# A change to a kernel

A Trainium2 kernel in raw Bass. Each change is traced through the code before it is run; then its result is given, and at the end why.

## The inputs

The reference program's inputs, by name, type and shape:

~~~text
x: float32 [4, 512, 256]
ctx_1024: float32 [4, 512, 256]
g_xattn: float32 [1]
g_ffn: float32 [1]
L0_xattn_Wq: float32 [256, 256]
L0_xattn_bq: float32 [256]
L0_xattn_Wk: float32 [256, 256]
L0_xattn_bk: float32 [256]
L0_xattn_Wv: float32 [256, 256]
L0_xattn_bv: float32 [256]
L0_xattn_Wo: float32 [256, 256]
L0_xattn_bo: float32 [256]
L0_ffn_w_router: float32 [256, 8]
L0_ffn_fc1_w: float32 [8, 256, 512]
L0_ffn_fc2_w: float32 [8, 256, 256]
L0_ffn_gate_w: float32 [256, 512]
L0_ffn_up_w: float32 [256, 512]
L0_ffn_down_w: float32 [512, 256]
~~~

## The kernel

This version passes the check below. Parts that the changes do not touch are left out, as marked.

~~~python
from contextlib import ExitStack
import concourse.bass as bass
from concourse import mybir
P = 128
ALU = mybir.AluOpType
ACT = mybir.ActivationFunctionType
AX = mybir.AxisListType
F32 = mybir.dt.float32
F32R = mybir.dt.float32r
U32 = mybir.dt.uint32
I32 = mybir.dt.int32
def flamingo_layer(nc, x, ctxT, g_xattn, g_ffn, WqT, bq, WkT, bk, WvT, bv, WoT, bo,
                   w_router, fc1_w, fc2_w, gate_w, up_w, down_w, out):
    B, S, D = x.shape
    H = 16
    DK = D // H
    T = B * S
    NT = T // P
    TB = S // P
    DC = D // P
# ... lines 21 to 25 left out
    G = 4
    NG = H // G
    GROUPS = B * NG
    TERMS = 3
    Q_PART = [0, 1, 0]
    K_PART = [0, 0, 1]
    UNIT = 2 * TERMS
    HALF = P // 2
    KS = TERMS * DK
    KM = KS + 2
    VW = 2 * DK
    VS = DK + 1
# ... lines 38 to 50 left out
    q_scr = nc.dram_tensor("q_parts", (B, 2, D, S), F32, kind="Internal").ap()
    k_scr = nc.dram_tensor("k_parts", (B, 2, D, S), F32, kind="Internal").ap()
    TURNED = GROUPS - 2
    r_scr = nc.dram_tensor("o_scales", (TURNED, G, S), F32, kind="Internal").ap()
# ... lines 55 to 60 left out
    with ExitStack() as stack:
        def sb(name, shape, dt=F32):
            return stack.enter_context(nc.sbuf_tensor(name, shape, dt))
        def sem(name):
            return stack.enter_context(nc.semaphore(name))
        def sems(name, n):
            return [sem(f"{name}{i}") for i in range(n)]
        ident = sb("ident", [P, P])
        before = sb("before", [P, P])
        ones = sb("ones", [P, P])
        W = {n: sb(f"w_{n}", [P, DC, D]) for n in "qkvo"}
# ... lines 72 to 92 left out
        minus_half = sb("minus_half", [P, NT])
        with nc.sbuf_tensor("QK", [P, 8192], F32R) as QK:
            pass
        R1 = sb("R1", [P, 8192])
        R2 = sb("R2", [P, 8192])
        R3 = sb("R3", [P, 8192])
        R4 = sb("R4", [P, NT * VROW + 1024])
        PS = stack.enter_context(nc.psum_tensor("PS", [P, 8, 512], F32))
        fc1 = R3[:, :].rearrange("p (c e n) -> p c e n", c=DC, e=E)
        XN = R2[:, 0:2048].rearrange("p (s t d) -> p s t d", s=2, t=TB)
        XNT = R2[:, 2048:4096].rearrange("p (s c n) -> p s c n", s=2, c=DC)
        CT = R2[:, 4096:6144].rearrange("p (s c n) -> p s c n", s=2, c=DC)
        QP = R3[:, 4096:8192].rearrange("p (j a n) -> p j a n", j=4, a=2)
        QS = [QK[:, 1024 * g:1024 * (g + 1)].rearrange("p (h n) -> p h n", h=2) for g in range(NG)]
        KST = [QK[:, 4096 + 1024 * g:4096 + 1024 * (g + 1)].rearrange("p (h n) -> p h n", h=2) for g in range(NG)]
        PT = R2[:, :].rearrange("p (k h n) -> p k h n", k=TB, h=G)
        VA = R4[:, 0:NT * VROW].rearrange("p (t w) -> p t w", t=NT)
        PART = [R3[:, 2560 + 512 * n:2560 + 512 * (n + 1)] for n in range(TB - 1)]
        OT = [R4[:, NT * VROW + 512 * i:NT * VROW + 512 * (i + 1)] for i in range(2)]
        nmax = sb("nmax", [P, 2, G * TB])
        nmax_parts = sb("nmax_parts", [P, 2, 2, G * TB])
        mturned = sb("mturned", [P, 2, 2 * G * TB])
        mparts = sb("mparts", [2 * G * TB, 2, P])
# ... lines 116 to 122 stand in the diff
        H2T = R1[:, 0:4096].rearrange("p (c n) -> p c n", c=DC)
        SG = R2[:, 4096:5120].rearrange("p (s n) -> p s n", s=2)
        HS = R1[:, 4096:8192].rearrange("p (s c n) -> p s c n", s=2, c=IC)
        XG = R4[:, 3072:3072 + UN * DT].rearrange("p (s d) -> p s d", s=UN)
        XGT = R4[:, 768:1536].rearrange("p (s d) -> p s d", s=UN)
        HE = R4[:, 1536:2304].rearrange("p (s d) -> p s d", s=UN)
        HET = R4[:, 2304:3072].rearrange("p (s d) -> p s d", s=UN)
        SE = R2[:, 5120:5888].rearrange("p (s d) -> p s d", s=UN)
        YE = R2[:, 5888:6656].rearrange("p (s d) -> p s d", s=UN)
        FU1 = R2[:, 0:4096].rearrange("p (g c n) -> p g c n", g=UP, c=DC)
        FU2 = R1[:, 4096:6144].rearrange("p (g c n) -> p g c n", g=UP, c=IE // P)
        GA = R3[:, :].rearrange("p (t k d) -> p t k d", t=NT, k=2)
        LG = sb("LG", [P, NT, E])
        mx8 = sb("mx8", [P, NT, 8])
        ix8 = sb("ix8", [P, NT, 8], U32)
        ixf = sb("ixf", [P, NT, 2])
        io8 = sb("io8", [P, E])
        io16 = sb("io16", [P, NT])
        io40 = sb("io40", [P, WHOLE])
        unit_at = sb("unit_at", [P, MIXED])
        unit_io = sb("unit_io", [1, 2, UP * MIXED])
        io4 = sb("io4", [P, UP])
        ecap = sb("ecap", [P, E])
# ... lines 146 to 175 left out
        w_in = {n: sem(f"w_in_{n}") for n in ("q", "k", "v", "o", "router", "shared", "fc1", "fc2", "bias", "small")}
        x_in = sems("x_in", B)
        ct_in = sems("ct_in", 2)
        const_ready, consts, units_io = sem("const_ready"), sem("consts"), sem("units_io")
        fu1_dve, fu1_act, fu2_dve, fu2_act = (sem(n) for n in ("fu1_dve", "fu1_act", "fu2_dve", "fu2_act"))
        scaled = sem("scaled")
        ln_stats, ln_mv, ln_ve, ln_rstd = sem("ln_stats"), sem("ln_mv"), sem("ln_ve"), sem("ln_rstd")
        xn_ready, xt_done, xnt_ready = sem("xn_ready"), sem("xt_done"), sem("xnt_ready")
        qk_done, v_done = sem("qk_done"), sem("v_done")
        wq_scaled = sem("wq_scaled")
        high_ready, low_ready, full_ready = sem("high_ready"), sem("low_ready"), sem("full_ready")
        qp_out = sems("qp_out", 4)
        va_ready = sem("va_ready")
        bv_ready, bvo_done, bo_scaled = sem("bv_ready"), sem("bvo_done"), sem("bo_scaled")
        va_ones = sem("va_ones")
        ld_group = sems("ld_group", NG)
        kones = sem("kones")
        smax_done, max_ready = sems("smax_done", 2), sem("max_ready")
        high_max, split_ready, turned_max, m_ready = sem("high_max"), sem("split_ready"), sem("turned_max"), sem("m_ready")
        m_in = sems("m_in", 2)
        summed = sem("summed")
        st_done, exp_done, pv_done, sums_out = sems("st_done", 2), sem("exp_done"), sem("pv_done"), sem("sums_out")
# ... lines 198 to 204 stand in the diff
        tg_bo_ready, x_biased = sem("tg_bo_ready"), sem("x_biased")
        h2_ready, h2_t, lg_done, lg_ready = (sem(n) for n in ("h2_ready", "h2_t", "lg_done", "lg_ready"))
        dve_route, chosen, ranked, placed = sem("dve_route"), sem("chosen"), sem("ranked"), sem("placed")
        counted, table_ready, gap_ready, exp_sc = sem("counted"), sem("table_ready"), sem("gap_ready"), sem("exp_sc")
        tokens_in, token_of, dest_ready, combined = (sem(n) for n in ("tokens_in", "token_of", "dest_ready", "combined"))
        zero_ready, zero_out, padded, scattered = sem("zero_ready"), sem("zero_out"), sem("padded"), sem("scattered")
        gu_done, silu_ready, hs_ready, down_done, base_ready = (sem(n) for n in ("gu_done", "silu_ready", "hs_ready", "down_done", "base_ready"))
        xg_in = sems("xg_in", UN)
        xg_t, xgt_ready, h1_done, se_ready, he_ready, he1 = (sem(n) for n in ("xg_t", "xgt_ready", "h1_done", "se_ready", "he_ready", "he1"))
        he_t, het_ready, y_done, y_ready = (sem(n) for n in ("he_t", "het_ready", "y_done", "y_ready"))
        y_out = sems("y_out", UN)
        ga_in = sems("ga_in", B)
        tile_ready, out_done = sem("tile_ready"), sem("out_done")
        block = stack.enter_context(nc.Block())
        def wait(eng, s, n):
            if not isinstance(n, int) or n > 0:
                eng.wait_ge(s, n)
        def mixed(j):
            return j in MIXED_AT
        def rows_in(j):
            return sum(16 * UP if mixed(i) else 16 for i in range(j % UN, j + 1, UN))
        def table_column(j):
# ... lines 227 to 229 left out
        STEPS = GROUPS * TB
# ... lines 231 to 250 left out
        def ring_bank(*name):
            return (TURN_OF[name] + 2) % 4
        def pairs_at(i, kt):
            first = EARLY + TB * (TB * i + kt)
            return [n for n in range(first, first + TB, 2) if n < GROUPS * G * TB]
        BE = B - 2
        COMBINED = ((0, 0, 0, 8), (2, 2, 2, 2))
        TAIL = TB * GROUPS - 6
# ... lines 259 to 287 left out
        def ctt(b, c):
            n = DC * b + c
            return CTX[:, n, :] if n < TURNED // 2 else CTT
        def times(i):
            return 16 * (i // 2 + 1)
        def pack_heads(queue, i, heads, done):
            for j in heads:
                at = G * DK * (i % 2) + DK * j
                queue.dma_start(CTX[at:at + DK, i // 2, :], OT[i % 2][P // G * j:P // G * j + DK, :]).then_inc(done[i % 2], 16)
        @block.sync
        def _(sp):
            sp.dma_start(CT[:, 0, :, :], ctxT[:, 0:S].rearrange("(c p) n -> p c n", p=P)).then_inc(ct_in[0], 16)
            sp.dma_start(W["k"][:, :, :], WkT.rearrange("(c p) n -> p c n", p=P)).then_inc(w_in["k"], 16)
            sp.dma_start(W["q"][:, :, :], WqT.rearrange("(c p) n -> p c n", p=P)).then_inc(w_in["q"], 16)
            sp.dma_start(CT[:, 1, :, :], ctxT[:, S:2 * S].rearrange("(c p) n -> p c n", p=P)).then_inc(ct_in[1], 16)
# ... lines 303 to 310 left out
            sp.dma_start(W["o"][:, :, :], WoT.rearrange("(c p) n -> p c n", p=P)).then_inc(w_in["o"], 16)
# ... lines 312 to 320 left out
            def load_group(i, pieces=range(UNIT)):
                b, g = divmod(i, NG)
                if i >= NG:
                    for r in range(2):
                        sp.wait_ge(st_done[r], G // 2 * TB * (i - NG + 1))
                else:
                    sp.wait_ge(kones, g + 1)
                rows = slice(g * G * DK, (g + 1) * G * DK)
                for piece in pieces:
                    t, r = divmod(piece, 2)
                    at = slice(HALF * r + t * DK, HALF * r + (t + 1) * DK)
                    sp.dma_start(QS[g][at, :, :].bitcast(F32),
                                 q_scr[b, Q_PART[t], rows, :].rearrange("(h r d) n -> r d h n", r=2, d=DK)[r])\
                      .then_inc(ld_group[g], 16)
                    sp.dma_start(KST[g][at, :, :].bitcast(F32),
                                 k_scr[b, K_PART[t], rows, :].rearrange("(h r d) n -> r d h n", r=2, d=DK)[r])\
                      .then_inc(ld_group[g], 16)
            def load_max(i):
                sp.wait_ge(m_ready, TB * (i + 1))
                for part in range(2):
                    sp.dma_start(QS[i % NG][KS + part:P:HALF, :, :].bitcast(F32).rearrange("p h n -> p (h n)"),
                                 mparts[G * TB * part:G * TB * (part + 1), i % 2, :]).then_inc(m_in[i % 2], 16)
            def load_sums(i):
                sp.wait_ge(summed, (TB - 1) * (i + 1))
                sp.dma_start(DENS[:, i % 2, :], OT[i % 2][DK:P:P // G, :].rearrange("j (q n) -> j q n", n=G * TB)).then_inc(den_in[i % 2], 16)
            def store_scale(i):
                sp.wait_ge(scale_ready, i + 1)
                sp.dma_start(r_scr[i].rearrange("j (q n) -> (j q) n", n=G * TB), SCALE[:, i % 2, :]).then_inc(scale_out[i % 2], 16)
            def load_scale(i):
# ... lines 350 to 358 stand in the diff
                    sp.dma_start(fc1[:, c, e, :], fc1_w[e, c * P:(c + 1) * P, :].rearrange("e p n -> p e n"))\
                      .then_inc(w_in["fc1"], 16)
                for c in range(IE // P):
                    sp.dma_start(fc2[:, c, e, :], fc2_w[e, c * P:(c + 1) * P, :].rearrange("e p n -> p e n"))\
                      .then_inc(w_in["fc2"], 16)
            EXPERTS_AT = {GROUPS - NG: (0,), GROUPS - 2: (1, 2)}
            store_parts(0)
            parts_stored(0)
            load_group(0)
            store_parts(1)
            load_group(1)
            store_parts(2)
            load_group(2, range(0, 4))
            load_max(0)
            load_group(2, range(4, UNIT))
            load_group(3)
            store_parts(3)
            for i in range(GROUPS):
                if i and (i + 3) % NG == 0 and i + 3 < GROUPS:
                    parts_stored((i + 3) // NG)
# ... lines 379 to 387 stand in the diff
                    store_scale(i - 2)
                if 0 <= i - 3 < TURNED:
                    load_scale(i - 3)
                if i == GROUPS - NG + 1:
                    for t_, src in ((wgate, gate_w), (wup, up_w), (wdown, down_w)):
                        sp.dma_start(t_[:, :, :], src.rearrange("(c p) n -> p c n", p=P)).then_inc(w_in["shared"], 16)
                    sp.wait_ge(wr_zero, 1)
                    sp.dma_start(wr[:, :, 0:E], w_router.rearrange("(c p) n -> p c n", p=P)).then_inc(w_in["router"], 16)
                if i == 4:
                    parts_stored(B - 1)
                for e in EXPERTS_AT.get(i, ()):
                    load_expert(e)
                if i == GROUPS - 1:
                    sp.wait_ge(zero_ready, 3)
                    sp.dma_start(slot_x[E * CAP:ROWS, :].rearrange("(n p) d -> p n d", p=P),
                                 ZERO[:, :].unsqueeze(1).to_broadcast([P, SPARE, DT])).then_inc(zero_out, 16)
            load_scale(TURNED - 1)
            for e in range(3, E):
                if e == 5:
                    sp.wait_ge(summed, (TB - 1) * GROUPS)
                load_expert(e)
            pad_row = [sp.alloc_register(f"pad_row_{e}") for e in range(E)]
            load_row = [sp.alloc_register(f"load_row_{u}") for u in range(UN)]
# ... lines 411 to 448 left out
            for b in range(B):
                sp.dma_start(GA[:, b * TB:(b + 1) * TB, :, :].rearrange("p t k d -> p t (k d)"),
                             token_y[2 * b * S:2 * (b + 1) * S, :].rearrange("(t p k) d -> p t (k d)", p=P, k=2))\
# ... lines 452 to 462 left out
        def _(pool):
# ... lines 464 to 514 left out
                for k in range(TB):
                    at = slice(32 * k, 32 * (k + 1))
                    nc.gpsimd.tensor_copy(mparts[:, i % 2, at], mturned[at, i % 2, :]).then_inc(m_ready, 1)
                pool.wait_ge(m_ready, TB * (i + 1))
            pool.wait_ge(kones, NG)
            pool.wait_ge(w_in["small"], 64)
            for c in range(DC):
                nc.gpsimd.tensor_scalar(bv_wide[:, c, :], ones[:, :], bv_col[:, c:c + 1], None, ALU.mult).then_inc(bv_ready, 1)
            pool.wait_ge(bv_ready, DC)
            pool.wait_ge(scaled, 3)
            nc.gpsimd.tensor_scalar(tg_bo[:, :], bo_row[:, :], tg[:, 0:1], None, ALU.mult).then_inc(bo_scaled, 1)
            pool.wait_ge(bo_scaled, 1)
            def rest_of_parts(b, j):
                pool.wait_ge(full_ready, 4 * (b - 2) + j + 1)
                pool.wait_ge(low_ready, 4 * b + j)
                nc.gpsimd.tensor_tensor(QP[:, j, 1, :], QP[:, j, 1, :], QP[:, j, 0, :], ALU.subtract).then_inc(low_ready, 1)
            def rstd_second(b):
                pool.wait_ge(ln_ve, B + b + 1)
                sl = slice(b * TB, (b + 1) * TB)
                nc.gpsimd.tensor_tensor(rstd[:, sl], var_eps[:, sl], minus_half[:, sl], ALU.pow).then_inc(ln_rstd, 1)
                pool.wait_ge(wo_done, 2 * (b + 1))
                nc.gpsimd.iota(CH[:, sl, D], [[2 * P, TB]], base=2 * P * TB * b, channel_multiplier=2,
                               allow_small_or_imprecise_dtypes=True).then_inc(tokens_in, 1)
# ... lines 538 to 545 stand in the diff
                for t in (b * TB + n for n in tiles):
                    for k in range(2):
                        nc.gpsimd.indirect_dma_start(slot_x, bass.IndirectOffsetOnAxis(ap=pos[:, t, k:k + 1], axis=0),
                                                     CH[:, t, :], None).then_inc(scattered, 16)
            nc.gpsimd.memset(taken[:, E:E + 1], 0.0).then_inc(units_io, 1)
            nc.gpsimd.iota(io4[:, :], [[UR, UP]], base=0, channel_multiplier=0,
                           allow_small_or_imprecise_dtypes=True).then_inc(units_io, 1)
            for g in range(UP):
                pool.wait_ge(units_io, 2 + g)
                nc.gpsimd.iota(unit_at[UR * g:UR * (g + 1), :], [[UP, MIXED]], base=g, channel_multiplier=0,
                               allow_small_or_imprecise_dtypes=True).then_inc(units_io, 1)
            pool.wait_ge(units_io, 2 + UP)
            nc.gpsimd.iota(unit_io[:, 0, :], [[1, UP * MIXED]], base=0, channel_multiplier=0,
                           allow_small_or_imprecise_dtypes=True).then_inc(units_io, 1)
            nc.gpsimd.iota(unit_io[:, 1, :], [[UR, UP * MIXED]], base=0, channel_multiplier=0,
                           allow_small_or_imprecise_dtypes=True).then_inc(units_io, 1)
            pool.wait_ge(units_io, 4 + UP)
            for b in (2, 3):
                for j in range(4):
                    if b == 3 and j == 1:
                        split_max(0)
                        pool.wait_ge(low_ready, 4 * b + j)
                        max_rows(0)
                    rest_of_parts(b, j)
            pool.wait_ge(xn_ready, NT)
            pool.wait_ge(tg_bo_ready, 1)
            def bias_x(tiles):
                for t in tiles:
                    nc.gpsimd.tensor_tensor(X[:, t, :], X[:, t, :], tg_bo[:, :], ALU.add).then_inc(x_biased, 1)
            def pack_out(i):
                pool.wait_ge(summed, (TB - 1) * (i + 1))
                pack_heads(pool, i, (0, 1, 2, 3), ctx_in)
            def add_part(i, kt):
                pool.wait_ge(sums_out, TB * i + kt + 1)
                pool.wait_ge(summed, (TB - 1) * i + kt - 1)
                nc.gpsimd.tensor_tensor(OT[i % 2], OT[i % 2], PART[kt - 1], ALU.add).then_inc(summed, 1)
            for i in range(TURNED + 1):
                if i:
                    add_part(i - 1, 3)
                split_max(i + 1)
                max_rows(i + 1)
                if i:
# ... lines 588 to 598 stand in the diff
            scale_context(TURNED // 2 - 2)
            add_part(TURNED, 2)
            add_part(TURNED, 3)
            rstd_second(1)
            scale_context(TURNED // 2 - 1)
            add_part(TURNED + 1, 1)
            add_part(TURNED + 1, 2)
            add_part(TURNED + 1, 3)
            scatter(0, (0,))
            rstd_second(2)
            scatter(0, (1, 2, 3))
            scatter(1, (0, 1))
            rstd_second(3)
            scatter(1, (2, 3))
            for b in range(2, B):
                scatter(b)
            for j in range(SLOTS):
                pool.wait_ge(dest_ready, j + 1)
                pool.wait_ge(y_ready, j + 1)
                nc.gpsimd.indirect_dma_start(token_y, bass.IndirectOffsetOnAxis(ap=dest[:, j:j + 1], axis=0),
                                             YE[:, j % UN, :], None).then_inc(y_out[j % UN], 16)
        @block.scalar
        def _(act):
            act.dma_start(W["v"][:, :, :], WvT.rearrange("(c p) n -> p c n", p=P)).then_inc(w_in["v"], 16)
# ... lines 623 to 625 left out
            def v_copy(b, at_bank, h):
                act.wait_ge(v_done, 2 * b + h + 1)
                at = slice(b * TB + 2 * h, b * TB + 2 * h + 2)
                nc.scalar.copy(VA[:, at, 0:H * VS].rearrange("p t (h w) -> p t h w", w=VS)[:, :, :, 0:DK],
                               at_bank.rearrange("p (t h w) -> p t h w", t=2, w=DK)).then_inc(va_ready, 1)
            act.wait_ge(va_ones, 1)
            v_copy(0, PS[:, v_bank(0, 0), :], 0)
            v_copy(0, PS[:, v_bank(0, 1), :], 1)
# ... lines 634 to 638 left out
            for c in range(DC):
                nc.scalar.activation(W["q"][:, c, :], W["q"][:, c, :], ACT.Copy, scale=0.25).then_inc(wq_scaled, 1)
            def xnt_copy(b):
                if b >= 2:
                    act.wait_ge(qk_done, 4 * (b - 1))
# ... lines 644 to 648 left out
            def first_part(b, j):
                act.wait_ge(qk_done, 4 * b + j + 1)
# ... lines 651 to 657 left out
            def load_context(b):
                act.wait_ge(v_done, 2 * (b - 1))
                act.dma_start(CT[:, b % 2, :, :], ctxT[:, b * S:(b + 1) * S].rearrange("(c p) n -> p c n", p=P)).then_inc(ct_in[b % 2], 16)
            for b in range(B):
                if b == 2:
                    for h in range(2):
                        v_copy(b, PS[:, v_bank(b, h), :], h)
# ... lines 665 to 670 left out
                if b == 0:
                    xnt_copy(0)
                    v_copy(1, PS[:, v_bank(1, 0), :], 0)
                if 0 < b < B - 1:
                    xnt_copy(b + 1)
                first_part(b, 2)
                first_part(b, 3)
                if b == 0:
                    xnt_copy(1)
                if b == 0:
                    v_copy(1, PS[:, v_bank(1, 1), :], 1)
            def sums_copy(n):
                i, kt = divmod(n, TB)
                act.wait_ge(pv_done, n + 1)
                if kt == 0 and 2 <= i < TURNED + 2:
                    act.wait_ge(ctx_in[i % 2], G * times(i - 2))
                    act.wait_ge(den_in[i % 2], times(i - 2))
                if kt and i:
                    act.wait_ge(summed, (TB - 1) * (i - 1) + kt)
                nc.scalar.copy(PART[kt - 1] if kt else OT[i % 2], PS[:, ring_bank("sums", n), :]).then_inc(sums_out, 1)
            def h2t_first(b):
                act.wait_ge(h2_t, 2 * b + 1)
                nc.scalar.copy(H2T[:, 0, b * S:(b + 1) * S], PS[:, bank("h2_t", b, 0), :]).then_inc(h2t_ready[0], 1)
# ... lines 694 to 699 stand in the diff
                        if i == 0 and kt == 2 and j == 2:
                            act.wait_ge(v_done, 2 * B)
                        nc.scalar.activation(PT[:, kt, j, :], PS[:, ring_bank("score", TB * i + kt, j), :], ACT.Exp).then_inc(exp_done, 1)
# ... lines 703 to 710 stand in the diff
            def silu(b, c):
                n = IC * b + c
                act.wait_ge(gu_done, n + 1)
                if n >= 2:
                    act.wait_ge(hs_ready, n - 1)
                nc.scalar.activation(SG[:, n % 2, :], PS[:, gu_bank(n, 0), :], ACT.Silu).then_inc(silu_ready, 1)
            silu(0, 0)
            silu(0, 1)
            h2t_first(2)
            silu(0, 2)
            silu(0, 3)
            h2t_first(3)
            for b in range(1, BE):
                for c in range(IC):
                    silu(b, c)
                if b == 1:
                    act.wait_ge(gap_ready, 1)
                    nc.scalar.activation(sc[:, 1, :], sc[:, 0, :], ACT.Exp).then_inc(exp_sc, 1)
            act.wait_ge(xg_t, 1)
            nc.scalar.copy(XGT[:, 0, :], PS[:, 0, 0:D]).then_inc(xgt_ready, 1)
            def hidden_copy(j, u):
                act.wait_ge(he_t, j + 1)
# ... lines 733 to 749 left out
            for j in range(SLOTS):
                u = j % UN
                act.wait_ge(h1_done, j + 1)
                wait(act, he_ready, j - UN + 1)
# ... lines 754 to 770 left out
        def _(dve):
# ... lines 772 to 780 left out
            def normalise(b, n0, dst, ready):
                dve.wait_ge(ln_rstd, n0 + b + 1)
                for t in range(TB):
                    tt = b * TB + t
                    nc.vector.tensor_scalar(dst(t), X[:, tt, :], mv[:, tt, 0:1], rstd[:, tt:tt + 1],
                                            ALU.subtract, ALU.mult).then_inc(ready, 1)
# ... lines 787 to 835 left out
            def scale_of(i):
# ... lines 837 to 839 left out
                nc.vector.reciprocal(SCALE[:, i % 2, :], DENS[:, i % 2, :]).then_inc(scale_ready, 1)
            def denominators(i):
# ... lines 842 to 845 left out
                nc.vector.reciprocal(rden[:, i % 2, :, :], o[:, :, :, DK]).then_inc(rden_ready, 1)
            def head_out(i):
                dve.wait_ge(rden_ready, i - TURNED + 1)
                o = PS[:, 7, :].rearrange("p (q h w) -> p q h w", q=TB, h=G)
                nc.vector.tensor_tensor(
                    LAST[:, :, (i - TURNED) * G * DK:(i - TURNED + 1) * G * DK].rearrange("p q (h w) -> p q h w", h=G),
                    o[:, :, :, 0:DK], rden[:, i % 2, :, :].unsqueeze(3).to_broadcast([P, TB, G, DK]),
                    ALU.mult).then_inc(ctx_ready, 1)
            def bias_row():
                dve.wait_ge(bo_scaled, 1)
                dve.wait_ge(bvo_done, 1)
                nc.vector.scalar_tensor_tensor(out=tg_bo[:, :], in0=PS[:, 3, 0:D], scalar=tg[:, 0:1], in1=tg_bo[:, :],
                                               op0=ALU.mult, op1=ALU.add).then_inc(tg_bo_ready, 1)
# ... lines 859 to 861 left out
            def residual(b, halves=(0, 1)):
                dve.wait_ge(x_biased, TB * (b + 1))
                for h in halves:
                    dve.wait_ge(wo_done, 2 * b + h + 1)
                    tt = slice(b * TB + 2 * h, b * TB + 2 * h + 2)
                    nc.vector.scalar_tensor_tensor(out=X[:, tt, :], in0=PS[:, bank("wo", b, h), :].rearrange("p (t d) -> p t d", t=2),
                                                   scalar=tg[:, 0:1], in1=X[:, tt, :], op0=ALU.mult, op1=ALU.add)\
# ... lines 869 to 872 left out
            def h2t_second(b):
                dve.wait_ge(h2_t, 2 * b + 2)
                for r in range(2):
                    dve.wait_ge(st_done[r], G // 2 * TB * (GROUPS - 1 + b // 2))
                nc.vector.tensor_copy(H2T[:, 1, b * S:(b + 1) * S], PS[:, bank("h2_t", b, 1), :]).then_inc(h2t_ready[1], 1)
# ... lines 878 to 887 left out
            def hidden(b, c):
# ... lines 889 to 892 left out
                nc.vector.tensor_tensor(HS[:, b % 2, c, :], SG[:, n % 2, :], PS[:, gu_bank(n, 1), :], ALU.mult)\
                    .then_inc(hs_ready, 1)
            def shared_out(b, h):
                dve.wait_ge(down_done, 2 * b + h + 1)
                tt = slice(b * TB + 2 * h, b * TB + 2 * h + 2)
                nc.vector.scalar_tensor_tensor(out=X[:, tt, :], in0=PS[:, 6 + h, :].rearrange("p (t d) -> p t d", t=2),
                                               scalar=tg[:, 1:2], in1=X[:, tt, :], op0=ALU.mult, op1=ALU.add)\
                    .then_inc(base_ready, 1)
            def shared_tile(t):
                dve.wait_ge(down_done, 2 * (B - 1) + t + 1)
                nc.vector.scalar_tensor_tensor(out=X[:, NT - TB + t, :], in0=PS[:, down_bank(B - 1, t), 0:D],
                                               scalar=tg[:, 1:2], in1=X[:, NT - TB + t, :], op0=ALU.mult, op1=ALU.add)\
# ... lines 905 to 915 left out
            def choose(b):
# ... lines 917 to 923 left out
                step(nc.vector.tensor_tensor(OH[:, sl, :, :], io8[:, :].unsqueeze(1).unsqueeze(1).to_broadcast([P, TB, 2, E]),
                                             ixf[:, sl, :].unsqueeze(3).to_broadcast([P, TB, 2, E]), ALU.is_equal))
# ... lines 926 to 933 left out
            def place(b):
                sl = slice(b * TB, (b + 1) * TB)
                dve.wait_ge(ranked, b + 1)
                step(nc.vector.tensor_tensor(RK[:, :, :], PS[:, bank("rank", b), 0:TB * E].rearrange("p (t e) -> p t e", t=TB),
                                             ecap[:, :].unsqueeze(1).to_broadcast([P, TB, E]), ALU.add))
                step(nc.vector.tensor_tensor(PM[:, sl, :, :], OH[:, sl, :, :],
                                             RK[:, :, :].unsqueeze(2).to_broadcast([P, TB, 2, E]), ALU.mult))
# ... lines 941 to 943 left out
            def tabulate():
                dve.wait_ge(counted, 1)
                total = PS[:, bank("count", 0), 0:E]
                step(nc.vector.tensor_tensor(cnt_gt[:, :, :], total.unsqueeze(2).to_broadcast([P, E, NT]),
                                             io16[:, :].unsqueeze(1).to_broadcast([P, E, NT]), ALU.is_ge))
                nc.vector.tensor_tensor(pad[:, :], PS[0:1, bank("count", 0), 0:E], ecap[0:1, :], ALU.add).then_inc(table_ready, 1)
                step(nc.vector.tensor_reduce(tl[:, 0, :], cnt_gt[:, :, :], AX.X, ALU.add))
                many([nc.vector.scalar_tensor_tensor(out=rest_of[:, :], in0=tl[:, 0, :], scalar=-float(P), in1=total,
                                                     op0=ALU.mult, op1=ALU.add),
                      nc.vector.tensor_scalar(hop[:, 0, :], tl[0:1, 0, :], -float(P), float(CAP), ALU.mult, ALU.add)])
                summed(tl)
                step(nc.vector.tensor_tensor(ge[:, 0, 0:WHOLE, :], io40[:, :].unsqueeze(2).to_broadcast([P, WHOLE, E]),
                                             tl[:, 3, :].unsqueeze(1).to_broadcast([P, WHOLE, E]), ALU.is_ge))
                many([nc.vector.tensor_tensor(ge[0:1, 1, 0:WHOLE, :], ge[0:1, 0, 0:WHOLE, :],
                                              hop[:, 0, :].unsqueeze(1).to_broadcast([1, WHOLE, E]), ALU.mult),
                      nc.vector.tensor_reduce(eidf[:, 0:WHOLE], ge[:, 0, 0:WHOLE, :], AX.X, ALU.add)])
                step(nc.vector.tensor_reduce(rowf[:, 0:WHOLE], ge[0:1, 1, 0:WHOLE, :], AX.X, ALU.add))
                nc.vector.scalar_tensor_tensor(out=row[:, :], in0=io40[0:1, :], scalar=float(P), in1=rowf[:, 0:WHOLE],
                                               op0=ALU.mult, op1=ALU.add).then_inc(table_ready, 1)
# ... lines 963 to 967 left out
            def tabulate_units():
                dve.wait_ge(units_io, 4 + UP)
                dve.wait_ge(table_ready, 3)
                many([nc.vector.tensor_tensor(rest_gt[:, :, :], rest_of[:, :].unsqueeze(2).to_broadcast([P, E, UP]),
                                              io4[:, :].unsqueeze(1).to_broadcast([P, E, UP]), ALU.is_gt),
                      nc.vector.tensor_scalar(capped[:, :], tl[:, 3, :], float(WHOLE), float(P), ALU.min, ALU.mult)])
# ... lines 974 to 976 left out
                step(nc.vector.scalar_tensor_tensor(out=un[:, 2, :], in0=tl[:, 0, :], scalar=float(UP), in1=un[:, 1, :],
                                                    op0=ALU.mult, op1=ALU.add))
                step(nc.vector.scalar_tensor_tensor(out=un[:, 0, :], in0=taken[:, 0:E], scalar=-1.0 / UR, in1=un[:, 2, :],
                                                    op0=ALU.mult, op1=ALU.add))
                many([nc.vector.tensor_scalar(hop[:, 1, :], un[0:1, 0, :], -float(UR), float(CAP), ALU.mult, ALU.add),
# ... lines 982 to 984 left out
                many([nc.vector.tensor_tensor(gem[:, :, :], unit_at[:, :].unsqueeze(2).to_broadcast([P, MIXED, E]),
                                              un[:, 3, :].unsqueeze(1).to_broadcast([P, MIXED, E]), ALU.is_ge),
                      nc.vector.tensor_tensor(ge[0:1, 0, :, :], unit_io[:, 0, :].unsqueeze(2).to_broadcast([1, UP * MIXED, E]),
                                              un[0:1, 3, :].unsqueeze(1).to_broadcast([1, UP * MIXED, E]), ALU.is_ge)])
                many([nc.vector.tensor_reduce(eidf[:, WHOLE:SLOTS], gem[:, :, :], AX.X, ALU.add),
                      nc.vector.tensor_reduce(ueidf[:, :], ge[0:1, 0, :, :], AX.X, ALU.add),
                      nc.vector.tensor_tensor(ge[0:1, 1, :, :], ge[0:1, 0, :, :],
                                              hop[:, 0, :].unsqueeze(1).to_broadcast([1, UP * MIXED, E]), ALU.mult)])
# ... lines 993 to 1030 left out
            for i in range(GROUPS):
                for kt in range(TB):
                    pairs = pairs_at(i, kt)
                    for h in range(2):
                        for n in pairs[h:h + 1]:
                            two_max(n)
                        if kt == 1 and h == 1 and i + 1 < GROUPS:
                            turn_max(i + 1)
                        if kt == (1 if i == GROUPS - 1 else 2) and h == 0 and 0 <= i - 2 < TURNED:
# ... lines 1040 to 1046 left out
            denominators(GROUPS - 1)
            head_out(GROUPS - 1)
# ... lines 1049 to 1079 left out
            def scales():
# ... lines 1081 to 1083 left out
                step(nc.vector.tensor_tensor(sc[:, 0, :], sc[:, 1, :], sc[:, 3, :], ALU.mult))
                step(nc.vector.tensor_scalar(scg[:, 0, :], sc[:, 3, :], tg[:, 1:2], None, ALU.mult))
                step(nc.vector.tensor_scalar(scg[:, 1, :], sc[:, 0, :], tg[:, 1:2], None, ALU.mult))
            def slot_result(j):
                u = j % UN
                dve.wait_ge(y_done, j + 1)
                wait(dve, y_out[u], j // UN * 16)
# ... lines 1091 to 1116 left out
            for j in range(SLOTS):
                it, u = divmod(j, UN)
                dve.wait_ge(se_ready, j + 1)
                wait(dve, he_t, j - UN + 1)
                nc.vector.tensor_tensor(HE[:, u, :], SE[:, u, :], PS[:, 1 + u, IE:I2], ALU.mult).then_inc(he_ready, 1)
# ... lines 1122 to 1137 left out
            def combine(t):
                dve.wait_ge(ga_in[t // TB], 16)
                dve.wait_ge(base_ready, 2 * min(t // TB + 1, B - 1))
                nc.vector.scalar_tensor_tensor(out=X[:, t, :], in0=GA[:, t, 0, :], scalar=scg[:, 0, t:t + 1],
                                               in1=X[:, t, :], op0=ALU.mult, op1=ALU.add).then_inc(combined, 1)
                dve.wait_ge(combined, t + 1)
                nc.vector.scalar_tensor_tensor(out=X[:, t, :], in0=GA[:, t, 1, :], scalar=scg[:, 1, t:t + 1],
                                               in1=X[:, t, :], op0=ALU.mult, op1=ALU.add).then_inc(tile_ready, 1)
# ... lines 1146 to 1160 left out
        def _(pe):
# ... lines 1162 to 1175 left out
            def scores_for_max(n):
                i, (h, r, qt), _ = max_tile(n)
                b, g = divmod(i, NG)
                if n % (G * TB) == 0:
                    pe.wait_ge(ld_group[g], 16 * 2 * UNIT * (b + 1))
# ... lines 1181 to 1189 left out
                wait(pe, max_ready, max_user(n))
# ... lines 1191 to 1206 left out
            def value_rows(b, h, tiles=(0, 1)):
# ... lines 1208 to 1213 left out
                for t in (2 * h + n for n in tiles):
                    for c in range(DC):
                        last = mm(PS[:, v_bank(b, h), (t % 2) * D:(t % 2 + 1) * D], CT[:, b % 2, c, t * P:(t + 1) * P],
                                  W["v"][:, c, :], start=(c == 0), stop=(c == DC - 1))
                    if t % 2:
                        last.then_inc(v_done, 1)
            def chunk(b, j):
# ... lines 1221 to 1233 left out
                w, src = (W["k"], CT) if j < 2 else (W["q"], XNT)
# ... lines 1235 to 1237 left out
                last.then_inc(qk_done, 1)
                early_scores(EARLY_J[b][j])
            def bias_product():
# ... lines 1241 to 1243 left out
                for c in range(DC):
                    last = mm(PS[:, 3, 0:D], bv_wide[:, c, :], W["o"][:, c, :], start=(c == 0), stop=(c == DC - 1))
# ... lines 1246 to 1269 left out
            def last_value_rows(h, n):
                if n == 0:
                    turn_free("v", h)
                if n == 0 and h == 0:
                    pe.wait_ge(full_ready, 7)
                t = 2 * h + n
                for c in range(DC):
                    last = mm(PS[:, ring_bank("v", h), n * D:(n + 1) * D], CT[:, (B - 1) % 2, c, t * P:(t + 1) * P],
                              W["v"][:, c, :], start=(c == 0), stop=(c == DC - 1))
                if n:
                    last.then_inc(v_done, 1)
            def values(i, kt):
# ... lines 1282 to 1289 left out
                for j in range(G):
                    last = mm(PS[32 * j:32 * j + VW, ring_bank("sums", n), :], VA[:, b * TB + kt, (g * G + j) * VS:(g * G + j) * VS + VW], PT[:, kt, j, :],
                              start=True, stop=True, tile_position=(0, 32 * j))
                last.then_inc(pv_done, 1)
            def out_transpose(i):
                pe.wait_ge(summed, (TB - 1) * (i + 1))
                pe.wait_ge(max_ready, maxima(G * TB * GROUPS))
                wait(pe, ctx_ready, i - TURNED)
# ... lines 1298 to 1300 left out
            def bank_free(kind, b, part=0):
                n = USERS.index((kind, b, part))
                if n < 3:
                    pe.wait_ge(max_ready, maxima(G * TB * GROUPS))
# ... lines 1305 to 1316 left out
            def last_transpose():
                pe.wait_ge(ctx_ready, GROUPS - TURNED)
# ... lines 1319 to 1322 left out
            def out_projection(b, halves=(0, 1)):
                pe.wait_ge(w_in["o"], 16)
                pe.wait_ge(ctx_scaled, min(DC * (b + 1), TURNED // 2))
                if b == B - 1:
                    pe.wait_ge(ctt_ready[1], 1)
                for h in halves:
                    bank_free("wo", b, h)
                    for t in range(2):
                        for c in range(DC):
                            last = mm(PS[:, bank("wo", b, h), t * D:(t + 1) * D],
                                      ctt(b, c)[:, (2 * h + t) * P:(2 * h + t + 1) * P],
                                      W["o"][:, c, :], start=(c == 0), stop=(c == DC - 1))
# ... lines 1335 to 1343 left out
            def router(b):
# ... lines 1345 to 1348 left out
                for t in range(TB):
                    for c in range(DC):
                        last = mm(PS[32 * t:32 * (t + 1), bank("router", b), 0:P], wr[:, c, :],
                                  H2T[:, c, b * S + t * P:b * S + (t + 1) * P],
# ... lines 1353 to 1377 left out
                    out_projection(2, (1,))
                    h2_transpose(1)
                if n == 5:
                    rank(0)
                    router(1)
            pe.wait_ge(consts, 9)
            for i in range(GROUPS):
                b, g = divmod(i, NG)
                pe.wait_ge(m_in[i % 2], 32 * (i // 2 + 1))
                if i < NG:
                    pe.wait_ge(kones, g + 1)
                def scores(kt, j):
                    n = G * (TB * i + kt) + j
                    if n == 1:
                        pe.wait_ge(tg_bo_ready, 1)
                    if n == 2:
                        pe.wait_ge(full_ready, 8)
                    turn_free("score", TB * i + kt, j)
                    h, r = divmod(j, 2)
                    at = slice(HALF * r, HALF * r + KM)
                    mm(PS[:, ring_bank("score", TB * i + kt, j), :], KST[g][at, h, kt * P:(kt + 1) * P], QS[g][at, h, :],
                       start=True, stop=True).then_inc(st_done[r], 1)
                for kt in range(TB):
# ... lines 1401 to 1411 stand in the diff
                        scores_for_max(n + 1)
                    if i == 0 and kt < 2:
                        last_value_rows(kt, 1)
                    scores(kt, 3)
                    if kt:
                        values(i, kt - 1)
                    elif i:
                        values(i - 1, TB - 1)
                    if kt == 1 and i > TURNED:
                        out_transpose(i - 1)
                    tail(TB * i + kt - TAIL)
            values(GROUPS - 1, TB - 1)
            def gate_or_up(b, c, k):
                n = IC * b + c
                if k == 0:
                    if n == 0:
                        pe.wait_ge(w_in["shared"], 48)
                        pe.wait_ge(exp_done, G * TB * GROUPS)
                    if n == 1:
                        pe.wait_ge(sums_out, STEPS)
                    if c == 0:
                        for d in range(DC):
# ... lines 1434 to 1437 left out
                for d in range(DC):
                    last = mm(PS[:, gu_bank(n, k), :], w[:, d, c * P:(c + 1) * P], H2T[:, d, b * S:(b + 1) * S],
# ... lines 1440 to 1453 left out
            def down(b, open_parts=0):
                for c in range(IC):
                    pe.wait_ge(hs_ready, IC * b + c + 1)
                    if b == 0:
                        pe.wait_ge(ctx_ready, GROUPS - TURNED)
# ... lines 1459 to 1467 left out
            out_transpose(GROUPS - 1)
# ... lines 1469 to 1507 left out
            def transpose_rows(j):
                u = j % UN
                pe.wait_ge(xg_in[u], rows_in(j))
                wait(pe, xgt_ready, j)
# ... lines 1512 to 1514 left out
            def transpose_hidden(j):
                u = j % UN
                pe.wait_ge(he_ready, j + 1)
                wait(pe, het_ready, j)
# ... lines 1519 to 1521 left out
            def first_product(j):
                u = j % UN
                pe.wait_ge(xgt_ready, j + 1)
                wait(pe, he_ready, j - UN + 1)
# ... lines 1526 to 1539 left out
            def second_product(j):
                u = j % UN
                pe.wait_ge(het_ready, j + 1)
                wait(pe, y_ready, j - UN + 1)
# ... lines 1544 to 1595 left out
def kernel(**inputs):
# ... lines 1597 to 1600 left out
    B, S, D = a['x'].shape
    laid = [
        a['x'],
        a['ctx_1024'].reshape(B * S, D).T,
# ... lines 1605 to 1616 left out
    args.append(nc.dram_tensor("out_dram", (B, S, D), F32, kind="ExternalOutput").ap())
# ... lines 1618 to 1620 left out
~~~

## The check

Each version is built for the chip and then run in the instruction-level simulator with its race detector on. The run must end, and the outputs must be finite and agree with the reference within bounds. A version can fail by a data race, a semaphore race, a deadlock, NaN or inf, wrong values, a read of memory that it has not written, or a refusal by the build. The simulator fills memory that was never written with NaN and refuses most reads of bytes that still belong to an earlier tile. The race detector takes semaphore waits and drains, with what follows from them, as order. Queue order serves between TensorE's matmuls and transposes, except in the row-tile case below; on another engine it does not order a compute instruction's write after an earlier compute instruction's read, whatever the distance. It also counts as data races, when nothing orders them, two engines on one PSUM bank and 32-partition quadrant, reads included; two matmuls from different row tiles of one tiling mode into one bank and quadrant; and two Pool instructions in which different Q7 cores both read or both write the same 16 partitions, the cores being counted from each operand's start partition. A wait on an engine's compute instruction covers its earlier compute instructions. Most reads of SBUF or PSUM bytes last written under another tensor's name are refused, padding included.

## Change 1, to the kernel above

~~~diff
--- before.py
+++ after.py
@@ -116,7 +116,7 @@
         rden = sb("rden", [P, 2, TB, G])
         DENS = sb("DENS", [P, 2, G * TB])
         SCALE = sb("SCALE", [P, 2, G * TB])
-        SCALES = W["v"][:, :, :].rearrange("p c d -> p (c d)")
+        SCALES = [W[n][:, :, :].rearrange("p c d -> p (c d)") for n in "vq"]
         CTX = CH[:, :, :].rearrange("p t d -> p (t d)")[:, 24:24 + TURNED // 2 * S].rearrange("p (n s) -> p n s", s=S)
         LAST = W["k"][:, :, :].rearrange("p c d -> p (c d)").rearrange("p (q w) -> p q w", q=TB)
         CTT = R4[:, 0:512]
@@ -198,7 +198,7 @@
         ot_t, rden_ready, ctx_ready = sem("ot_t"), sem("rden_ready"), sem("ctx_ready")
         ctx_in = sems("ctx_in", 2)
         den_in, scale_out = sems("den_in", 2), sems("scale_out", 2)
-        scale_ready, scale_in, ctx_scaled = sem("scale_ready"), sems("scale_in", 2), sem("ctx_scaled")
+        scale_ready, scale_in, ctx_scaled = sem("scale_ready"), sems("scale_in", 4), sem("ctx_scaled")
         ct_t, wo_done, x1_ready = (sem(n) for n in ("ct_t", "wo_done", "x1_ready"))
         ctt_ready, h2t_ready = sems("ctt_ready", DC), sems("h2t_ready", DC)
         wr_zero, lt_done, lt_ready = sem("wr_zero"), sem("lt_done"), sem("lt_ready")
@@ -350,9 +350,11 @@
                 sp.wait_ge(scale_out[i % 2], times(i))
                 if i == 0:
                     sp.wait_ge(v_done, 2 * B)
-                wait(sp, ctx_scaled, i // 2)
-                sp.dma_start(SCALES[64 * (i % 2):64 * (i % 2 + 1), :],
-                             r_scr[i].unsqueeze(1).to_broadcast([G, DK, S])).then_inc(scale_in[i % 2], 16)
+                if i == 2:
+                    sp.wait_ge(qk_done, 4 * B)
+                wait(sp, ctx_scaled, i // 2 - 1)
+                sp.dma_start(SCALES[i // 2 % 2][64 * (i % 2):64 * (i % 2 + 1), :],
+                             r_scr[i].unsqueeze(1).to_broadcast([G, DK, S])).then_inc(scale_in[i % 4], 16)
             def load_expert(e):
                 e = slice(e, e + 1)
                 for c in range(DC):
@@ -379,9 +381,11 @@
                 if 0 < i and i + 3 < GROUPS:
                     load_group(i + 3, (0, 1))
                     sp.wait_ge(exp_done, G * (TB * i + 1))
-                    load_group(i + 3, range(2, UNIT))
+                    load_group(i + 3, (2, 3))
                 if i + 1 < GROUPS:
                     load_max(i + 1)
+                if 0 < i and i + 3 < GROUPS:
+                    load_group(i + 3, (4, 5))
                 if 0 <= i - 1 < TURNED:
                     load_sums(i - 1)
                 if 0 <= i - 2 < TURNED:
@@ -538,8 +542,8 @@
             def scale_context(n):
                 for h in range(2):
                     pool.wait_ge(ctx_in[h], 16 * G * (n + 1))
-                    pool.wait_ge(scale_in[h], 16 * (n + 1))
-                nc.gpsimd.tensor_tensor(CTX[:, n, :], CTX[:, n, :], SCALES, ALU.mult).then_inc(ctx_scaled, 1)
+                    pool.wait_ge(scale_in[2 * (n % 2) + h], 16 * (n // 2 + 1))
+                nc.gpsimd.tensor_tensor(CTX[:, n, :], CTX[:, n, :], SCALES[n % 2], ALU.mult).then_inc(ctx_scaled, 1)
             def scatter(b, tiles=(0, 1, 2, 3)):
                 pool.wait_ge(tokens_in, 2 + b)
                 pool.wait_ge(placed, b + 1)
@@ -588,11 +592,11 @@
                     pack_out(i - 1)
                 else:
                     bias_x(range(4))
+                if i >= 5 and i % 2:
+                    scale_context((i - 5) // 2)
                 if i < 12:
                     bias_x(range(4 + i, 5 + i))
                 add_part(i, 1)
-                if i >= 5 and i % 2:
-                    scale_context((i - 5) // 2)
                 if i < TURNED:
                     add_part(i, 2)
             rstd_second(0)
@@ -694,6 +698,8 @@
             for i in range(GROUPS):
                 for kt in range(TB):
                     for j in range(G):
+                        if i == 0 and kt < 2 and j == 3:
+                            v_copy(B - 1, PS[:, ring_bank("v", kt), :], kt)
                         act.wait_ge(st_done[j % 2], G // 2 * (TB * i + kt) + j // 2 + 1)
                         if i:
                             act.wait_ge(pv_done, TB * (i - 1) + kt + 1)
@@ -703,8 +709,6 @@
                         n = TB * i + kt - TAIL
                         if j == 3 and n in (2, 4):
                             h2t_first(n // 2 - 1)
-                    if i == 0 and kt < 2:
-                        v_copy(B - 1, PS[:, ring_bank("v", kt), :], kt)
                     if TB * i + kt:
                         sums_copy(TB * i + kt - 1)
             sums_copy(STEPS - 1)
@@ -1401,11 +1405,11 @@
                     pairs = pairs_at(i, kt)
                     scores(kt, 0)
                     scores(kt, 1)
+                    if i == 0 and kt < 2:
+                        last_value_rows(kt, 0)
                     for n in pairs[0:1]:
                         scores_for_max(n)
                         scores_for_max(n + 1)
-                    if i == 0 and kt < 2:
-                        last_value_rows(kt, 0)
                     scores(kt, 2)
                     for n in pairs[1:2]:
                         scores_for_max(n)
~~~

### Trace

1. Hunks in order.
 - `SCALES` becomes a list over `W["v"]` and `W["q"]`, each a [128, 512] fp32 view.
 - `scale_in` grows from 2 to 4 semaphores.
 - `load_scale`: new `qk_done` wait at i == 2, `ctx_scaled` wait lowered from i//2 to i//2 - 1, buffer `i // 2 % 2`, semaphore `i % 4`.
 - SP loop: pieces 2..5 of `load_group(i + 3)` split, with `load_max(i + 1)` between (2, 3) and (4, 5).
 - `scale_context`: waits on `scale_in[2 * (n % 2) + h]` for `16 * (n // 2 + 1)` and reads `SCALES[n % 2]`.
 - Pool loop: `scale_context` moves ahead of `bias_x` and `add_part(i, 1)`.
 - ACT: `v_copy(B - 1, ...)` moves from after the four exps of kt 0 and 1 to before the exp of j == 3.
 - PE: `last_value_rows(kt, 0)` moves ahead of the first pair of `scores_for_max`.

2. Sizes. S = 512 from the 512-wide banks, TB = 4, D = 256, DC = 2, DK = 16. The Pool loop over b in (2, 3) and the other uses fit B = 4, so GROUPS = 16, TURNED = 14 and n runs 0..6. `W["q"]` is [128, 2, 256], so its view is [128, 512], like `CTX[:, n, :]`. Each DMA fills 64 rows from [4, 16, 512], which is 64 rows of 512. All Pool operands are in SBUF and start at partition 0, which suits Pool. No SBUF is added.

3. Indices of the double buffer. Let i = 2n + h.
 - The writer uses buffer n % 2, rows 64h, and semaphore i % 4 = 2(n % 2) + h, which is the index in `scale_context`.
 - First trips: i = 0, 1 use semaphores 0, 1 and buffer v. i = 2, 3 use 2, 3 and buffer q. i = 4 uses semaphore 0 again, to reach 32.
 - The reader with n = 0 waits for 16, with n = 2 for 32, and with n = 6 for 64. Semaphore 0 gets i = 0, 4, 8, 12, which is 64. The counts agree.

4. Can a buffer be overwritten while Pool reads it? DMA i = 4 waits `ctx_scaled` ≥ 1, so `scale_context(0)` has completed. For i = 12 the value is 5, so `scale_context(4)`, the previous reader of buffer v, has completed. i = 2, 3 have no earlier scale reader. The same wait puts each reuse of a semaphore after Pool's wait on its earlier count, so one DMA's partial increments cannot satisfy an older wait.

5. Who else uses `W["q"]`? ACT scales it in place (`wq_scaled`), and PE reads it in `chunk` for j ≥ 2. Each chunk ends in `last.then_inc(qk_done, 1)`, sixteen in all, and the new line `sp.wait_ge(qk_done, 4 * B)` stands before i = 2, with i = 3 later on SP. The last matmul read is therefore complete. The ACT writes precede those reads, provided the chunk waits for `wq_scaled`, in a left-out line. No printed line reads the q weights later. The bytes stay under the name w_q. For buffer v the `v_done` ≥ 8 wait at i == 0 remains.

6. Does the earlier `scale_context` close a cycle? At Pool iteration i = 2n + 5 it needs `load_scale(2n + 1)`, which SP issues in its iteration i - 1.
 - Take i = 5, n = 0, SP iteration 4. Its `load_max(5)` needs Pool's `max_rows(5)`, from Pool iteration 4. `load_sums(3)` needs `add_part(3, 3)`, the start of Pool iteration 4. `store_scale(2)` needs DVE's iteration 4 at kt 2. `load_scale(1)` needs no scaling.
 - Nothing there needs Pool's iteration 5 additions. Pool has by then passed `max_rows(6)`, whose turned maxima come from DVE iteration 5.
 - Middle, i = 9, n = 2: `load_scale(5)` needs `ctx_scaled` ≥ 1, long met.
 - Last, i = 13, n = 4: `load_scale(9)` needs ≥ 3, from `scale_context(2)` at i = 9. After the loop n = 5, 6 follow. `load_scale(12)` and `load_scale(13)` need 5, reached at i = 13.
 - `ctx_in` for n = 4 wants 320 on each semaphore, from `pack_out` of groups up to 9, issued by Pool iteration 10. No cycle appears.

7. Does a waiter lose coverage because `ctx_scaled` now comes before `bias_x` and `add_part`? `residual` waits on `x_biased` itself, and the users of OT wait on `summed`. PE's `out_projection` uses `ctx_scaled` only for CTX. The moved product touches CTX and W, disjoint from X, OT and PART, so no new pair arises with its Pool neighbours.

8. Are pieces 4, 5 of group i + 3 now too late? They stand behind `m_ready` ≥ 4(i + 2), hence behind DVE's `turn_max(i + 1)` at (i, kt 1). That requires the maxima of group i + 1.
 - EARLY is left out. `turn_max` at kt 1, h 1 needs tile 16i + 31 by then, which gives EARLY at least 24. `TAIL` = 58 is exactly the step where EARLY + 4·58 = 256 if EARLY is 24. The two agree.
 - If EARLY is 24, tile 16(i + 3) comes at step 4i + 6, which is (i + 1, kt 2). For i = 1 that would be tile 64 at step 10; for i = 12, tile 240 at step 54. PE reaches these after group i + 1 has begun, which itself needs `load_max(i + 1)`. No circular need.
 - PE waits for `16 * 2 * UNIT * (b + 1)`, the full 192 per group, and 2 + 2 + 2 pieces of two DMAs still add to 12. Every call repeats the `st_done` waits. `load_max(i + 1)` writes rows 48, 49 and 112, 113 of another group's slot, so the DMAs do not overlap.

9. ACT and PE at group 0. The ring order of turns is s0, s1, v, s2, s3, then sums; the move past `scores_for_max` does not change it if the maxima hold the other four banks. `ring_bank` yields only 0..3, and bank 7 waits for the final maxima, which fits. `TURN_OF` and `turn_free` are left out.
 - kt 0: ACT runs exp 0, 1, 2, then `v_copy` waiting `v_done` ≥ 7. PE issues `last_value_rows(0, 1)` before `scores(0, 3)`, and nothing before it needs exp 3. Then s3 needs s0's bank back, from exp 0. At kt 1, s1 takes v's bank, freed by the copy, now earlier.
 - kt 1: v takes the bank of step 0's s2, freed by exp 2. `v_done` = 8 is produced before `scores(1, 3)`. ACT advances.

10. Might a `va_ready` wait have covered the exp of j == 3? s2 of step 1 reuses s3's bank and `values(0, 0)` reads `PT[:, 0, 3, :]`. Their waits are in left-out lines. The separate `exp_done` count is the natural guard, and no printed line uses `va_ready` for it.

11. `pe.wait_ge(full_ready, 7)` now precedes the first pair of `scores_for_max` in the group loop. Could its increment depend on that pair? Pool's `rest_of_parts(3, 2)` needs count 7 before its group loop, and the printed DVE group loop shows no such increment. The prologue's DVE maxima end before that pair. The increments are in left-out lines, but nothing printed ties them to that pair.

12. Forecast. The riskiest new access is the scale DMA into `W["q"]`, closed by `qk_done` ≥ 16 for the matmuls and by `ctx_scaled` ≥ i//2 - 1 for reuse. Counts, buffers and progress orders agree. What remains is the hidden `turn_free` and `values` waits. A pass is expected.

Verdict before the run: it passes the check (chance of passing: 85 in 100).

### Result

The version passed the check. It also gave the right result on a Trainium2 chip.

## Why change 1 passed

A near version failed with a semaphore race:

~~~text
SemaphoreRace: SP (I-307) increments semaphore 176:scale_in0 from 16 to 32 and is not ordered after Pool (I-1490)'s wait for it >= 16, which can be met by SP (I-242) (incremented it to 16) and also by this update: on hardware the wait may pass after either.
~~~

From that version to this one:

~~~diff
--- before.py
+++ after.py
@@ -199,5 +199,5 @@
         ctx_in = sems("ctx_in", 2)
         den_in, scale_out = sems("den_in", 2), sems("scale_out", 2)
-        scale_ready, scale_in, ctx_scaled = sem("scale_ready"), sems("scale_in", 2), sem("ctx_scaled")
+        scale_ready, scale_in, ctx_scaled = sem("scale_ready"), sems("scale_in", 4), sem("ctx_scaled")
         ct_t, wo_done, x1_ready = (sem(n) for n in ("ct_t", "wo_done", "x1_ready"))
         ctt_ready, h2t_ready = sems("ctt_ready", DC), sems("h2t_ready", DC)
@@ -355,5 +355,5 @@
                 wait(sp, ctx_scaled, i // 2 - 1)
                 sp.dma_start(SCALES[i // 2 % 2][64 * (i % 2):64 * (i % 2 + 1), :],
-                             r_scr[i].unsqueeze(1).to_broadcast([G, DK, S])).then_inc(scale_in[i % 2], 16)
+                             r_scr[i].unsqueeze(1).to_broadcast([G, DK, S])).then_inc(scale_in[i % 4], 16)
             def load_expert(e):
                 e = slice(e, e + 1)
@@ -543,5 +543,5 @@
                 for h in range(2):
                     pool.wait_ge(ctx_in[h], 16 * G * (n + 1))
-                    pool.wait_ge(scale_in[h], 16 * (n + 1))
+                    pool.wait_ge(scale_in[2 * (n % 2) + h], 16 * (n // 2 + 1))
                 nc.gpsimd.tensor_tensor(CTX[:, n, :], CTX[:, n, :], SCALES[n % 2], ALU.mult).then_inc(ctx_scaled, 1)
             def scatter(b, tiles=(0, 1, 2, 3)):
@@ -699,4 +699,6 @@
                 for kt in range(TB):
                     for j in range(G):
+                        if i == 0 and kt < 2 and j == 3:
+                            v_copy(B - 1, PS[:, ring_bank("v", kt), :], kt)
                         act.wait_ge(st_done[j % 2], G // 2 * (TB * i + kt) + j // 2 + 1)
                         if i:
@@ -704,6 +706,4 @@
                         if i == 0 and kt == 2 and j == 2:
                             act.wait_ge(v_done, 2 * B)
-                        if i == 0 and kt < 2 and j == 3:
-                            v_copy(B - 1, PS[:, ring_bank("v", kt), :], kt)
                         nc.scalar.activation(PT[:, kt, j, :], PS[:, ring_bank("score", TB * i + kt, j), :], ACT.Exp).then_inc(exp_done, 1)
                         n = TB * i + kt - TAIL
~~~

The scale buffer now has two slots, and `wait(sp, ctx_scaled, i // 2 - 1)` gives 0 for i = 2 and 3, so SP may issue those DMAs before Pool's `scale_context(0)`. Bytes are safe: they go to `SCALES[1]`. The weak place is the count.

With `scale_in[i % 2]`, DMA i = 2 raises the semaphore on which Pool waits for 16 for group 0. The message names this: SP (I-307) takes `scale_in0` from 16 to 32, unordered after Pool (I-1490)'s wait for >= 16, set by SP (I-242). The DMA page says why this is real: two DMAs in flight on one semaphore can fill each other's count before the first has landed.

`scale_in[i % 4]` closes it. DMA i = 2 uses semaphore 2. Semaphore 0 returns at i = 4, behind `ctx_scaled` >= 1, which `scale_context(0)` raises after its waits. At i = 12 the wait is for 5, from `scale_context(4)`. The reader's `scale_in[2 * (n % 2) + h]` and `16 * (n // 2 + 1)` match: 16 at n = 0, 64 at n = 6, where semaphore 0 has had i = 0, 4, 8, 12.

The first kernel could keep two semaphores, since its wait was for `i // 2`, one `scale_context` (a pair of groups) stricter.

The last hunk between the two versions only moves `v_copy` ahead of the exp's `st_done` wait. It touches no `scale_in` line and adds no order between SP's DMA i = 2 and Pool's wait in `scale_context(0)`, so it has no part in this message.

The trace in hindsight. The forecast was right. Step 4 decided it: reuse of each semaphore stands behind `ctx_scaled`, so no later DMA meets an older wait. Step 3 matched indices and counts.

Step 5 left the `wq_scaled` wait open, steps 9 and 10 inferred the ring order and the guard of the last exp from unseen `turn_free` and `values`, step 8 inferred EARLY as 24, and step 11 left the `full_ready` increments open. The pass in the simulator settles the waits and orders among these for the check, but not EARLY as 24; on the chip one right result is shown, which does not prove order.

To carry over. When a DMA stream gets a second buffer and its back-pressure wait is loosened by one round, check that each semaphore's next increment is still ordered after the wait on its previous count, or after the increments which that wait counted; one semaphore per slot in flight does this.
